# Reordered weight-combination pass with per-tile loads, per-tile semaphores and a second buffer pair for two of the four source tiles

A Trainium2 kernel in raw Bass for eight cores, reviewed for correctness before it was run.

## The reference

~~~python
import numpy as np
import jax
import jax.numpy as jnp
def _softmax(x, axis=-1):
    return jax.nn.softmax(x, axis=axis)
def _gelu(x):
    return jax.nn.gelu(x, approximate=True)
def _silu(x):
    return jax.nn.silu(x)
def _sigmoid(x):
    return jax.nn.sigmoid(x)
def _layernorm(x, axis=-1, eps=1e-5):
    m = jnp.mean(x, axis=axis, keepdims=True)
    v = jnp.var(x, axis=axis, keepdims=True)
    return (x - m) / jnp.sqrt(v + eps)
def _scatter_add(tgt, idx, src, axis=0):
    return tgt.at[idx].add(src)
def _segment_sum(src, seg, n):
    return jax.ops.segment_sum(src, seg, n)
kernel_name = 'mk_recurrent_d1_jaxref_2048_cbf732'
def setup_inputs(seed: int = 0):
    np.random.seed(seed)
    _w = jnp.asarray
    def _L0_attn_setup():
        import jax, jax.numpy as jnp
        import numpy as np
        D_MODEL = 2048
        NHEAD = 16
        LN_EPS = 1e-05
        key = jax.random.key(seed)
        ks = jax.random.split(key, 6)
        scale = 1.0 / np.sqrt(D_MODEL)
        return {'x': jax.random.normal(ks[0], (4, 4096, D_MODEL), dtype=jnp.float32), 'Wq': jax.random.normal(ks[1], (D_MODEL, D_MODEL), dtype=jnp.float32) * scale, 'Wv': jax.random.normal(ks[2], (D_MODEL, D_MODEL), dtype=jnp.float32) * scale, 'Wg': jax.random.normal(ks[3], (D_MODEL, D_MODEL), dtype=jnp.float32) * scale, 'Wo': jax.random.normal(ks[4], (D_MODEL, D_MODEL), dtype=jnp.float32) * scale, 'beta': jnp.full((NHEAD,), -0.2, dtype=jnp.float32), 'ln_g': jnp.ones((D_MODEL,), dtype=jnp.float32), 'ln_b': jnp.zeros((D_MODEL,), dtype=jnp.float32)}
    _L0_attn_in = _L0_attn_setup()
    def _L0_ffn_setup():
        import jax, jax.numpy as jnp
        import numpy as np
        DIM = 2048
        INNER = 4 * DIM
        EPS = 1e-05
        def simple_rms_norm(x):
            d = x.shape[-1]
            n = jnp.linalg.norm(x, axis=-1, keepdims=True)
            return x / jnp.maximum(n, 1e-12) * jnp.sqrt(jnp.asarray(d, x.dtype))
        def activation_quant(x):
            scale = 127.0 / jnp.clip(jnp.max(jnp.abs(x), axis=-1, keepdims=True), EPS)
            return jnp.clip(jnp.round(x * scale), -128, 127) / scale
        def weight_quant(w):
            scale = 1.0 / jnp.clip(jnp.mean(jnp.abs(w)), EPS)
            return jnp.clip(jnp.round(w * scale), -1, 1) / scale
        def ste(x, q):
            return x + jax.lax.stop_gradient(q - x)
        def bitlinear158(x, w):
            xn = simple_rms_norm(x)
            xq = ste(xn, activation_quant(xn))
            wq = ste(w, weight_quant(w))
            return jnp.einsum('bsi,oi->bso', xq, wq)
        key = jax.random.key(seed)
        k1, k2, k3 = jax.random.split(key, 3)
        x = jax.random.normal(k1, (4, 2048, DIM), dtype=jnp.float32)
        w1 = jax.random.normal(k2, (INNER, DIM), dtype=jnp.float32) * DIM ** (-0.5)
        w2 = jax.random.normal(k3, (DIM, INNER), dtype=jnp.float32) * INNER ** (-0.5)
        return {'x': x, 'w1': w1, 'w2': w2}
    _L0_ffn_in = _L0_ffn_setup()
    _d = {
        "L0_attn_x": _L0_attn_in["x"],
        "L0_attn_Wq": _L0_attn_in["Wq"],
        "L0_attn_Wv": _L0_attn_in["Wv"],
        "L0_attn_Wg": _L0_attn_in["Wg"],
        "L0_attn_Wo": _L0_attn_in["Wo"],
        "L0_attn_beta": _L0_attn_in["beta"],
        "L0_attn_ln_g": _L0_attn_in["ln_g"],
        "L0_attn_ln_b": _L0_attn_in["ln_b"],
        "L0_ffn_w1": _L0_ffn_in["w1"],
        "L0_ffn_w2": _L0_ffn_in["w2"],
    }
    _x0 = _d["L0_attn_x"]
    _d["L0_attn_x"] = jax.random.normal(jax.random.fold_in(jax.random.key(seed), 1), (2, 16384, 2048), dtype=_x0.dtype)
    del _x0
    return _d
def reference(L0_attn_x, L0_attn_Wq, L0_attn_Wv, L0_attn_Wg, L0_attn_Wo, L0_attn_beta, L0_attn_ln_g, L0_attn_ln_b, L0_ffn_w1, L0_ffn_w2):
    def _L0_attn_ref(x, Wq, Wv, Wg, Wo, beta, ln_g, ln_b):
        import jax, jax.numpy as jnp
        import numpy as np
        D_MODEL = 2048
        NHEAD = 16
        LN_EPS = 1e-05
        B, S, D = x.shape
        H = NHEAD
        Dh = D // H
        q = (x @ Wq).reshape(B, S, H, Dh)
        v = (x @ Wv).reshape(B, S, H, Dh)
        lam = jax.nn.sigmoid(beta)[None, :, None]
        v_t = jnp.moveaxis(v, 1, 0)
        def step(prev, vt):
            new = lam * prev + vt
            return (new, new)
        _, rest = jax.lax.scan(step, v_t[0], v_t[1:])
        states = jnp.concatenate([v_t[:1], rest], axis=0)
        states = jnp.moveaxis(states, 0, 1)
        y = (q * states).reshape(B, S, D)
        mu = jnp.mean(y, axis=-1, keepdims=True)
        var = jnp.var(y, axis=-1, keepdims=True)
        y = (y - mu) * jax.lax.rsqrt(var + LN_EPS) * ln_g + ln_b
        gate = jax.nn.silu(x @ Wg)
        y = y * gate
        return y @ Wo
    def _L0_ffn_ref(x, w1, w2):
        import jax, jax.numpy as jnp
        import numpy as np
        DIM = 2048
        INNER = 4 * DIM
        EPS = 1e-05
        def simple_rms_norm(x):
            d = x.shape[-1]
            n = jnp.linalg.norm(x, axis=-1, keepdims=True)
            return x / jnp.maximum(n, 1e-12) * jnp.sqrt(jnp.asarray(d, x.dtype))
        def activation_quant(x):
            scale = 127.0 / jnp.clip(jnp.max(jnp.abs(x), axis=-1, keepdims=True), EPS)
            return jnp.clip(jnp.round(x * scale), -128, 127) / scale
        def weight_quant(w):
            scale = 1.0 / jnp.clip(jnp.mean(jnp.abs(w)), EPS)
            return jnp.clip(jnp.round(w * scale), -1, 1) / scale
        def ste(x, q):
            return x + jax.lax.stop_gradient(q - x)
        def bitlinear158(x, w):
            xn = simple_rms_norm(x)
            xq = ste(xn, activation_quant(xn))
            wq = ste(w, weight_quant(w))
            return jnp.einsum('bsi,oi->bso', xq, wq)
        h = jax.nn.gelu(bitlinear158(x, w1), approximate=False)
        h = jax.nn.gelu(h, approximate=False)
        return bitlinear158(h, w2)
    x = L0_attn_x
    xn = _layernorm(x, axis=-1)
    s = _L0_attn_ref(xn, L0_attn_Wq, L0_attn_Wv, L0_attn_Wg, L0_attn_Wo, L0_attn_beta, L0_attn_ln_g, L0_attn_ln_b)
    g = _silu(_L0_ffn_ref(xn, L0_ffn_w1, L0_ffn_w2))
    x = x + s * g
    return x
~~~

## The kernel before

This version passed the check below.

Parts that the change does not touch are left out, as marked.

~~~python
import numpy as np
import ml_dtypes
import concourse.bass as bass
import concourse.mybir as mybir
from concourse.bass_utils import run_bass_kernel_spmd
from contextlib import ExitStack
F32 = mybir.dt.float32
BF16 = mybir.dt.bfloat16
FP8 = mybir.dt.float8e4
I32 = mybir.dt.int32
AF = mybir.ActivationFunctionType
ALU = mybir.AluOpType
AX = mybir.AxisListType
D = 2048
INNER = 8192
NCORE = 8
TOK = 4096
PREF = 12288
NPT = PREF // 128
NT = 512
LN_EPS = 1e-5
SQD = 45.254833995939045
SQI = 90.50966799187809
Q, GV, GG, GO = 0, 1, 2, 3
ABS_SHARE = {0: 24, 1: 90, 2: 100, 3: 42}
QUANT_SHARE = {0: 36, 1: 20, 2: 20, 3: 32, 4: 20}
EARLY = 8
NE = EARLY // 2
SPLIT = 5
EARLY_AT = (0, 4, 10)
HR = 64 + EARLY
# ... lines 32 to 45 left out
ABS_BASE = {0: 0, 1: 24, 2: 114, 3: 214}
QUANT_BASE = {0: 0, 1: 36, 2: 56, 3: 76, 4: 108}
# ... lines 48 to 51 left out
PREF_HOME = [0, 1, 2, 3, 0, 1, 2, 3, 0, 1, 2, 4, 0, 1, 2, 4, 0, 1, 4, 0, 1, 4, 0, 1]
# ... lines 53 to 69 left out
def ring_up(b, k):
    if b == 0:
        return 128 + k
    if k >= NE:
        return 192 + 88 * (b - 1) + k
    return 160 + k if b == 1 else 224 + 88 * (b - 2) + k
def ring_down(b, r):
    if b == 0:
        return 160 + NE + r
    return 224 + 88 * (b - 1) + (NE if b < 7 else 0) + r
PASSES = ("M2", "M5", "M4", "M3", "M1", "M6", "M7")
COMBO = {"M2": 0, "M5": 1, "M1": 2, "M6": 3, "M7": 4}
T_PAIR = {2: ((1, 0), (0, 0), -1), 3: ((0, 1), (1, 1), -1), 4: ((0, 0), (1, 1), 1),
          5: ((0, 0), (0, 1), 1), 6: ((1, 0), (1, 1), 1)}
W_PAIR = ((2, 3, 1), (0, 1, 1), (0, 3, 1), (2, 0, -1), (1, 3, -1))
QUADRANT = ((1, 0), (0, 1), (1, 1), (0, 0))
def half_of(n):
    return ((n, 0), (n, 1), (n - 32, 0), (n - 96, 1))[n // 32]
def quad_tile(qd, t):
    a, pz = divmod(qd, 2)
    return 8 * (pz + 2 * (t // 2)) + a + 4 * (t % 2)
QUADS = ((0,), (1, 2), (3, 4), (5,))
def q_row_step(blk):
    return 37 if blk == 1 else 12
def q_step(blk, k):
    return 39 + k * 21 // 15 if blk == 1 else 14 + k * 43 // 15
def combo_at(ic):
    for qd, first in ((6, 8), (7, 24)):
        if first <= ic < first + 14:
            return qd, range(20 * (ic - first) // 14, 20 * (ic - first + 1) // 14)
    return 7, range(0)
# ... lines 101 to 112 left out
def _program(nc, tables):
    def dt(name, shape, dtyp, kind):
        return nc.dram_tensor(name, shape, dtyp, kind=kind).ap()
# ... lines 116 to 127 left out
    out_d = dt("out", [8, 16, 128, NT], F32, "ExternalOutput")
    wq1_d = dt("wq1", [32, 128, 4096], FP8, "Internal")
    wq2_d = dt("wq2", [32, 128, 4096], FP8, "Internal")
    wqs_d = dt("wqs", [5, 8, 128, 4096], FP8, "Internal")
    s_d = dt("sT", [2, 16, 128, 2048], BF16, "Internal")
    with ExitStack() as ctx:
# ... lines 134 to 137 left out
        OX, OY, ORING, OZ = 0, 65536, 131072, 147456
        OXT, OROW, OMACC, OBG, OQST, OP, OSM = 163840, 172032, 176128, 178176, 194560, 198656, 206848
# ... lines 140 to 144 left out
        xs = [at(f"xs{i}", 2048, F32, OZ + 8192 * i if i < 2 else OY + 8192 * (i - 2)) for i in range(4)]
        xt = [at(f"xt{i}", 512, F32, OXT + 2048 * i) for i in range(4)]
        xti = [at(f"xti{i}", 512, I32, OXT + 2048 * i) for i in range(4)]
        meanb = at("meanb", 512, F32, OROW)
        rsb = at("rsb", 512, F32, OROW + 2048)
# ... lines 150 to 154 left out
        xsq = [at(f"xsq{i}", 512, F32, OQST + 2048 * i) for i in range(2)]
        qst = [at(f"qst{i}", 2048, FP8, OQST + 2048 * i) for i in range(2)]
        junk = at("junk", 2048, BF16, OP)
        zb = at("zb", 2048, BF16, OP + 4096)
# ... lines 159 to 162 left out
        sst = [at(f"sst{i}", 2048, BF16, OP + 4096 * i) for i in range(2)]
        wf = [at(f"wf{i}", 4096, FP8, ORING + 4096 * i) for i in range(4)]
        xq = [at(f"xq{i}", 8192, BF16, OX + 16384 * i) for i in range(2)]
        ut = [at(f"ut{i}", 512, F32, OX + 32768 + 2048 * i) for i in range(2)]
        g1 = [at(f"g1{i}", 512, F32, OX + 36864 + 2048 * i) for i in range(2)]
        hsq = [at(f"hsq{i}", 512, F32, OX + 40960 + 2048 * i) for i in range(2)]
        qi = [at(f"qi{i}", 512, I32, OX + 45056 + 2048 * i) for i in range(2)]
        vt = [at(f"vt{i}", 512, F32, OX + 49152 + 2048 * i) for i in range(2)]
        sg = [at(f"sg{i}", 512, F32, OX + 53248 + 2048 * i) for i in range(2)]
        sin = [at(f"sin{i}", 512, BF16, OX + 57344 + 1024 * i) for i in range(4)]
        e1b = [at(f"e1b{i}", 512, F32, OX + 61440 + 2048 * i) for i in range(2)]
        hx = at("hx", 4096, BF16, OBG)
        qh = [at(f"qh{i}", 256, I32, OX + 45056 + 1024 * i) for i in range(4)]
        m2 = [at(f"m2{i}", 2048, F32, OX + 16384 * i) for i in range(2)]
        m5 = [at(f"m5{i}", 2048, F32, OX + 16384 * i + 8192) for i in range(2)]
        c11 = at("c11", 2048, F32, OXT)
        tops = at("tops", 4096, BF16, OBG + 8192)
        sg4 = [at(f"sg4{i}", 512, F32, OX + 53248 + 2048 * i if i < 2 else OQST + 2048 * (i - 2)) for i in range(4)]
        tin = [at(f"tin{i}", 4096, FP8, OX + 4096 * i) for i in range(4)]
        cout = [at(f"cout{i}", 4096, FP8, o) for i, o in enumerate((OBG + 8192, OBG + 12288, OQST, OZ))]
        alb = at("alb", 512, F32, OZ + 4096)
        e2b = at("e2b", 512, F32, OZ + 6144)
        hmax = [at(f"hmax{i}", 512, F32, OZ + 8192 + 2048 * i) for i in range(2)]
        hsum = [at(f"hsum{i}", 512, F32, OZ + 12288 + 2048 * i) for i in range(2)]
        xres = [at(f"xres{i}", 512, F32, OP + 2048 * i) for i in range(4)]
        def small(name, width, dtyp=F32):
            size = {F32: 4, BF16: 2}[dtyp]
            t = at(name, width, dtyp, OSM + spot[0])
            spot[0] += (width * size + 31) // 32 * 32
            return t
        ident = small("identsb", 128)
        ones = small("ones", 128)
        id16 = small("id16sb", 16, BF16)
        iota = small("iota", 1)
        beta = small("beta", 16)
# ... lines 198 to 205 left out
        MEAN = small("MEAN", 32)
        VAR = small("VAR", 32)
        RS = small("RS", 32)
        AQ = small("AQ", 32)
# ... lines 210 to 222 left out
        BASE = [small(f"BASE{i}", 64, BF16) for i in range(2)]
# ... lines 224 to 228 left out
        ps = [ctx.enter_context(nc.psum_tensor(f"ps{i}", [128, 512], F32)) for i in range(8)]
        def tally(name):
            return Tally(ctx.enter_context(nc.semaphore(name)), tables.setdefault(name, {}))
        T = tally("t_done")
        V = tally("v_done")
        S = tally("s_done")
        CL = tally("consts_loaded")
        XS = [tally(f"x_loaded{i}") for i in range(4)]
        XT = [tally(f"xt_loaded{i}") for i in range(4)]
        XP = [tally(f"xq_loaded{i}") for i in range(4)]
        P = tally("p_done")
        PF = [[tally(f"pref_loaded{h}{j}") for j in range(4)] for h in range(5)]
        BG = [tally(f"bg_loaded{i}") for i in range(4)]
        RG = [tally(f"ring_loaded{i}") for i in range(4)]
        RF = [tally(f"wq_loaded{i}") for i in range(4)]
        QS = [tally(f"quant_stored{i}") for i in range(2)]
        SS = [tally(f"s_stored{i}") for i in range(2)]
        XR = [tally(f"res_loaded{i}") for i in range(4)]
        SI = [tally(f"s_loaded{i}") for i in range(4)]
        OS = [tally(f"out_stored{i}") for i in range(4)]
        CI = [tally(f"quad_loaded{i}") for i in range(4)]
        CS = [tally(f"combo_stored{i}") for i in range(4)]
        def xn_at(c, n):
            return xn[:, 2048 * c + 512 * n:2048 * c + 512 * n + 512]
        def y_at(c, n):
            return y[:, 2048 * c + 512 * n:2048 * c + 512 * n + 512]
        def tok(t, n):
            return t[:, 512 * n:512 * n + 512]
        def h_at(b, ic):
            i = (64 * b + ic) % HR
            return y[:, 512 * i:512 * i + 512] if i < 64 else hx[:, 512 * (i - 64):512 * (i - 64) + 512]
        def up_bank(blk, ic):
            return ic % 4 if ic >= EARLY and blk < 2 else 4 + ic % 4
        def t_at(t):
            return tops[:, 256 * (t % 16):256 * (t % 16) + 256]
        def unit(dram, blk, u):
            hi, th = QUADRANT[u // 4]
            oc = 8 * hi + 2 * (u % 4)
            return dram[blk, oc:oc + 2, :, 256 * th:256 * th + 256].rearrange("o p t -> p o t")
        def two(ap):
            return ap.rearrange("p (o t) -> p o t", o=2)
        def e2_half(th):
            return e2b[:, 256 * th:256 * th + 256].rearrange("p (o t) -> p o t", o=1).broadcast_to([128, 2, 256])
        def bg_src(g):
            i, hh = g // 2, g % 2
            if i < 64:
                return w1_d[i, :, 1024 * hh:1024 * hh + 1024]
            return w2_d[(i - 64) // 2, :, 2048 * (i % 2) + 1024 * hh:2048 * (i % 2) + 1024 * hh + 1024]
        def quant_dst(j):
            dst = wq1_d if j < 64 else wq2_d
            return dst[(j % 64) // 2, :, 2048 * (j % 2):2048 * (j % 2) + 2048]
        def macc_of(n):
# ... lines 281 to 288 left out
        def sync(b):
            def load_x(n, m):
                i = 4 * n + m
                if n == 4 and m < 2:
                    b.wait_ge(V.sem, V.at("yg", 0, 63))
                elif i >= 4:
                    b.wait_ge(V.sem, V.at("xst", i - 4 if i < 6 else i - 2))
                r = 512 * n + 128 * m
# ... lines 297 to 312 left out
            def load_bg(g, k):
                if g < 4:
                    b.wait_ge(T.sem, T.at("pz", 22))
                elif g < 260:
                    b.wait_ge(S.sem, S.at("abs", g - 4))
                else:
                    b.wait_ge(V.sem, V.at("qf", g - 4))
                b.dma_start(out=bg[g % 4][:, :], in_=bg_src(k)).then_inc(BG[g % 4].sem, BG[g % 4].up("bg", g, k=16))
            def store_quant(j):
                b.wait_ge(V.sem, V.at("quant", j))
                b.dma_start(out=quant_dst(j), in_=qst[j % 2][:, :]).then_inc(QS[j % 2].sem, QS[j % 2].up("q", j, k=16))
            def load_pair(j):
                if j >= 2:
# ... lines 326 to 333 left out
            for n in range(4):
                for c in range(16):
                    load_xt(n, c)
                    if n < 3 and c in (1, 2, 5, 8):
                        load_x(n + 1, (1, 2, 5, 8).index(c))
            for s in range(48, 64):
                for g in abs_share(0, s):
# ... lines 341 to 352 left out
            for st in range(4):
                for s in range(64):
                    for j in quant_steps(st, s):
                        load_pair(QUANT_BASE[st] + j)
                    if st == GO and s % 2 == 1:
                        load_xq(s // 32, (s // 2) % 16)
            b.wait_ge(QS[0].sem, QS[0].at("q", 62))
            b.wait_ge(QS[1].sem, QS[1].at("q", 63))
            def load_ring(r, src):
                b.wait_ge(T.sem, T.at("blk", r - 4))
                b.dma_start(out=wf[r % 4][:, :], in_=src).then_inc(RF[r % 4].sem, RF[r % 4].up("w", r, k=16))
            for blk in range(8):
# ... lines 365 to 370 left out
                    store_quant(126)
                    store_quant(127)
                if blk < 7:
                    for k in range(NE):
                        load_ring(ring_up(blk + 1, k), wq1_d[k])
                if blk == 0:
                    for i in range(2):
                        b.wait_ge(QS[i].sem, QS[i].at("q", 126 + i))
                if blk == 0:
                    for r in range(32):
                        load_ring(ring_down(0, r), wq2_d[r])
                for r in range(56 if blk else 0):
                    m, qd = PASSES[r // 8], r % 8
                    if m in COMBO:
                        if blk == 1:
                            i = (5 * qd + COMBO[m]) % 4
                            b.wait_ge(CS[i].sem, CS[i].at("c", qd, COMBO[m]))
                        load_ring(ring_down(blk, r), wqs_d[COMBO[m], qd])
                    else:
                        load_ring(ring_down(blk, r), wq2_d[quad_tile(qd, 3 if m == "M4" else 0)])
            for i in range(4):
                b.wait_ge(OS[i].sem, OS[i].at("o", 7, 12 + i))
        def pool(b):
            def load_w(hf, st, c):
                r = ring_attn(hf, st, c)
                if r >= 4:
                    b.wait_ge(T.sem, T.at("blk", r - 4))
                b.dma_start(out=wr[r % 4][:, :], in_=W_d[st][c]).then_inc(RG[r % 4].sem, RG[r % 4].up("w", r, k=16))
            def load_pref(g):
                old = home_before(g)
                if old >= 0:
                    b.wait_ge(T.sem, T.at("pz", old))
                elif PREF_HOME[g] == 4:
                    b.wait_ge(V.sem, V.at("xst", 15))
                for i in range(4 * g, 4 * g + 4):
# ... lines 406 to 413 left out
            def add_sum(hf, s):
# ... lines 415 to 418 left out
                else:
                    b.wait_ge(P.sem, P.at("sumy", hf, s - 4))
                    b.tensor_tensor(tok(sumy, n), tok(sumy, n), y_at(c, n), ALU.add).then_inc(P.sem, P.up("sumy", hf, s))
            def add_square(hf, s):
                c, n = divmod(s, 4)
                b.wait_ge(S.sem, S.at("ysq", hf, s))
                if s >= 8:
                    b.wait_ge(P.sem, P.at("sumq", hf, s - 4))
                b.tensor_tensor(tok(sumq, n), tok(sumq, n), sqt[s % 2][:, :], ALU.add).then_inc(P.sem, P.up("sumq", hf, s))
            b.wait_ge(XS[3].sem, XS[3].at("x", 3))
            load_pref(0)
# ... lines 430 to 465 left out
            for i in range(2):
                b.wait_ge(SS[i].sem, SS[i].at("s", 1, 14 + i))
            def load_xq(blk, c):
                i = 128 + 16 * blk + c
                b.wait_ge(V.sem, V.at("xqi", i - 4))
                b.wait_ge(S.sem, S.at("xq", i - 4))
                b.dma_start(out=xt[i % 4][:, :], in_=xT_d[blk, c]).then_inc(XP[i % 4].sem, XP[i % 4].up("xt", i, k=16))
            def add_h(ic):
                b.wait_ge(S.sem, S.at("hsq", ic))
                if ic == 0:
                    b.tensor_copy(hsum[0][:, :], hsq[ic % 2][:, :]).then_inc(P.sem, P.up("hsum", ic))
                else:
                    b.wait_ge(P.sem, P.at("hsum", ic - 1))
                    b.tensor_tensor(hsum[0][:, :], hsum[0][:, :], hsq[ic % 2][:, :], ALU.add
                                    ).then_inc(P.sem, P.up("hsum", ic))
            def load_quad(qd):
                for t in range(4):
                    if qd == 0:
                        b.wait_ge(T.sem, T.at("up", 0, 63))
                        for i in range(2):
                            b.wait_ge(QS[i].sem, QS[i].at("q", 126 + i))
                    else:
                        b.wait_ge(V.sem, V.at("combo", qd - 1, 4))
                    b.dma_start(out=tin[t][:, :], in_=wq2_d[quad_tile(qd, t)]).then_inc(CI[t].sem, CI[t].up("t", qd, k=16))
            def store_combo(qd, i):
                k = (5 * qd + i) % 4
                b.wait_ge(V.sem, V.at("combo", qd, i))
                b.dma_start(out=wqs_d[i, qd], in_=cout[k][:, :]).then_inc(CS[k].sem, CS[k].up("c", qd, i, k=16))
            def load_units(blk, x):
                for j in range(4):
                    u = 4 * x + j
                    b.wait_ge(OS[j].sem, OS[j].n)
                    b.dma_start(out=two(xres[j][:, :]), in_=unit(xT_d, blk, u)).then_inc(XR[j].sem, XR[j].up("x", blk, u, k=16))
                    hi, th = QUADRANT[x]
                    oc, t0 = 8 * hi + 2 * j, 512 * (blk % 4) + 256 * th
                    b.dma_start(out=two(sin[j][:, :]), in_=s_d[blk // 4, oc:oc + 2, :, t0:t0 + 256].rearrange("o p t -> p o t")
                                ).then_inc(SI[j].sem, SI[j].up("s", blk, u, k=16))
            def finish(blk, u):
                j = u % 4
                t = sg4[j if blk else j % 2]
                b.wait_ge(S.sem, S.at("silu", blk, u))
                b.wait_ge(SI[j].sem, SI[j].at("s", blk, u))
                b.tensor_tensor(t[:, :], t[:, :], sin[j][:, :], ALU.mult).then_inc(P.sem, P.up("gs", blk, u))
                b.wait_ge(XR[j].sem, XR[j].at("x", blk, u))
                b.wait_ge(P.sem, P.at("gs", blk, u))
                b.tensor_tensor(xres[j][:, :], xres[j][:, :], t[:, :], ALU.add).then_inc(P.sem, P.up("fin", blk, u))
            def store_unit(blk, u):
                j = u % 4
                b.wait_ge(P.sem, P.at("fin", blk, u))
                b.dma_start(out=unit(out_d, blk, u), in_=two(xres[j][:, :])).then_inc(OS[j].sem, OS[j].up("o", blk, u, k=16))
            def load_next(blk, ic):
                if 0 <= ic - q_row_step(blk) + 3 < 4:
                    load_xq(blk + 1, ic - q_row_step(blk) + 3)
                for k in range(12):
                    if q_step(blk, k) + 1 == ic:
                        load_xq(blk + 1, k + 4)
            for ic in range(64):
                add_h(ic)
            load_quad(0)
            for pz in range(4):
                for j in range(4):
                    oc = 4 * pz + j
                    if pz > 0:
                        b.wait_ge(OS[j].sem, OS[j].n)
                    b.dma_start(out=xres[j][:, :], in_=xT_d[0, oc]).then_inc(XR[j].sem, XR[j].up("x", 0, oc, k=16))
                    b.dma_start(out=sin[j][:, :], in_=s_d[0, oc, :, 0:512]).then_inc(SI[j].sem, SI[j].up("s", 0, oc, k=16))
                for qd in QUADS[pz]:
                    for i in range(5):
                        store_combo(qd, i)
                    load_quad(qd + 1)
                for j in range(4):
                    oc = 4 * pz + j
                    finish(0, oc)
                    b.wait_ge(P.sem, P.at("fin", 0, oc))
                    b.dma_start(out=out_d[0, oc], in_=xres[j][:, :]).then_inc(OS[j].sem, OS[j].up("o", 0, oc, k=16))
            for blk in range(1, 8):
                for ic in range(EARLY, 64):
                    if blk == 1:
                        qd, pieces = combo_at(ic)
                        for piece in pieces:
                            if piece % 4 == 3:
                                store_combo(qd, piece // 4)
                            if (qd, piece) == (6, 19):
                                load_quad(7)
                    if blk < 7:
                        load_next(blk, ic)
                for x in range(4):
                    load_units(blk, x)
                    for j in range(4):
                        finish(blk, 4 * x + j)
                        store_unit(blk, 4 * x + j)
        def vector(b):
            def own():
                b.wait_ge(V.sem, V.n)
            b.memset(ones[:, :], 1.0).then_inc(V.sem, V.up())
            b.memset(cons[:, 0:1], LN_EPS).then_inc(V.sem, V.up())
            b.memset(cons[:, 1:2], 0.0).then_inc(V.sem, V.up("init"))
            def x_sub(n, m):
                i = 4 * n + m
# ... lines 565 to 597 left out
            def x_chunk(n, c):
# ... lines 599 to 601 left out
                own()
                b.tensor_tensor(t[:, :], t[:, :], meanb[:, :], ALU.subtract).then_inc(V.sem, V.up("xc", i))
                if c > 0:
                    x_max(n, c - 1)
                if c == 15:
                    x_max(n, c)
            def refine(f):
# ... lines 609 to 612 left out
                own()
                b.scalar_tensor_tensor(f[:, 8:16], f[:, 8:16], 0.5, f[:, 16:24], ALU.mult, ALU.add).then_inc(V.sem, V.up())
            def x_final(n, bank):
                cc = slice(4 * n, 4 * n + 4)
                b.wait_ge(T.sem, T.at("mtr", n))
                own()
                b.reduce_max(fx[:, 0:4], ps[bank][:, :].rearrange("p (m f) -> p m f", m=4), AX.X
                             ).then_inc(V.sem, V.up("xmx", n))
                b.tensor_tensor(fx[:, 4:8], RS[:, cc], RS[:, cc], ALU.mult).then_inc(V.sem, V.up())
                own()
                b.scalar_tensor_tensor(fx[:, 4:8], VAR[:, cc], float(D), fx[:, 4:8], ALU.mult, ALU.mult
                                       ).then_inc(V.sem, V.up())
                own()
# ... lines 626 to 634 left out
                own()
                b.tensor_tensor(fx[:, 20:24], fx[:, 8:12], RS[:, cc], ALU.mult).then_inc(V.sem, V.up())
                own()
                b.tensor_tensor(fx[:, 20:24], fx[:, 20:24], fx[:, 16:20], ALU.mult).then_inc(V.sem, V.up())
# ... lines 639 to 641 left out
                b.reciprocal(fx[:, 0:4], fx[:, 20:24]).then_inc(V.sem, V.up())
                b.tensor_scalar(E1[:, cc], fx[:, 20:24], 1.0 / 127.0, None, ALU.mult).then_inc(V.sem, V.up())
                own()
                b.scalar_tensor_tensor(fx[:, 0:4], fx[:, 16:20], 127.0, fx[:, 0:4], ALU.mult, ALU.mult
                                       ).then_inc(V.sem, V.up())
                own()
                b.tensor_tensor(AQ[:, cc], fx[:, 0:4], RS[:, cc], ALU.mult).then_inc(V.sem, V.up("xfin", n))
            def pref_expc(g):
                p = g % 2
# ... lines 651 to 653 left out
                for jj in range(4):
                    b.scalar_tensor_tensor(expc[p][:, 16 * jj:16 * jj + 16], lnl[:, :],
                                           float(128 * (NPT - 1 - 4 * g - jj)), expb[:, :], ALU.mult, ALU.add
                                           ).then_inc(V.sem, V.up("expc", g))
            def pref_stats(g, jj):
# ... lines 659 to 668 left out
            def pref_var(g):
# ... lines 670 to 675 left out
                own()
                b.tensor_tensor(pvar[p][:, 2:4], ptm[:, 2:4], ptm[:, 0:2], ALU.subtract).then_inc(V.sem, V.up("pvar", g))
            def pref_bias(g):
                b.wait_ge(S.sem, S.at("pln", g))
                b.tensor_scalar(pbias[g % 2][:, :], pln[g % 2][:, :], -0.5, None, ALU.mult).then_inc(V.sem, V.up("pbias", g))
            def pref_part(k, q):
                if q == 0:
                    if k > 0:
                        pref_var(k - 1)
                    if k < 24:
                        pref_expc(k)
                elif q == 1:
                    if k > 0:
                        pref_bias(k - 1)
                    if k < 24:
                        pref_stats(k, 0)
                elif q == 3 and k < 24:
                    pref_stats(k, 1)
            def q_rows(blk, banks):
# ... lines 695 to 698 left out
            def q_chunk(blk, c):
                i = 128 + 16 * blk + c
                X = XT[i % 4] if blk < 2 else XP[i % 4]
                b.wait_ge(X.sem, X.at("xt", i))
                own()
                b.tensor_tensor(xt[i % 4][:, :], xt[i % 4][:, :], meanb[:, :], ALU.subtract).then_inc(V.sem, V.up())
                own()
                b.tensor_tensor(xti[i % 4][:, :], xt[i % 4][:, :], rsb[:, :], ALU.mult).then_inc(V.sem, V.up("xqi", i))
# ... lines 707 to 713 left out
            for n in range(4):
                x_rows(n, (2, 3))
                for c in range(16):
                    x_chunk(n, c)
                    if n < 3 and c in (1, 4, 7, 10):
                        x_sub(n + 1, (1, 4, 7, 10).index(c))
                    if c < 15:
                        pref_part(3 * n + c // 5, c % 5)
# ... lines 722 to 739 left out
            for k in range(4):
                b.tensor_scalar(zb[0:16, 512 * k:512 * k + 512], ps[4 + k][0:16, :], zsum[0:16, 4:5], None, ALU.subtract
                                ).then_inc(V.sem, V.up("zb"))
            b.wait_ge(T.sem, T.at("ztr"))
            b.tensor_copy(zT[:, :], ps[7][:, 0:256]).then_inc(V.sem, V.up("zT"))
            def quant_pair(j):
                for hh in range(2):
                    g = 256 + 2 * j + hh
                    b.wait_ge(S.sem, S.at("qs", g))
                    if hh == 0 and j >= 2:
                        b.wait_ge(QS[j % 2].sem, QS[j % 2].at("q", j - 2))
                    b.tensor_scalar(qst[j % 2][:, 1024 * hh:1024 * hh + 1024], bgi[g % 4][:, :], 1.0, -1.0,
                                    ALU.min, ALU.max, saturate=False).then_inc(V.sem, V.up("qf", g))
# ... lines 753 to 756 left out
            for hf in range(2):
# ... lines 758 to 774 left out
                for s, (c, n) in enumerate(steps(hf, GV)):
# ... lines 776 to 784 left out
                    b.tensor_tensor_scan(St[s % 2][:, :], lam[:, c:c + 1].broadcast_to([128, 512]), ps[s % 4][:, :],
                                         carry[:, c:c + 1] if n == 0 else St[(s - 1) % 2][:, 511:512],
                                         ALU.mult, ALU.add).then_inc(V.sem, V.up("scan", hf, s))
                    b.wait_ge(V.sem, V.at("scan", hf, s))
                    b.tensor_tensor(y_at(c, n), St[s % 2][:, :], y_at(c, n), ALU.mult).then_inc(V.sem, V.up("y", hf, s))
# ... lines 790 to 799 left out
                for n in range(4):
# ... lines 801 to 804 left out
                    b.scalar_tensor_tensor(tok(sumq, n), ps[4 + n][:, :], 1.0 / D, nrmt[n % 2][:, :],
                                           ALU.mult, ALU.subtract).then_inc(V.sem, V.up())
                    own()
                    b.tensor_scalar(tok(sumq, n), tok(sumq, n), 0.0, None, ALU.max).then_inc(V.sem, V.up("yvar", hf, n))
                def gated(s):
# ... lines 810 to 812 left out
                    b.scalar_tensor_tensor(y_at(c1, n1), nrmt[s % 2][:, :], lnb[:, c1:c1 + 1], gate[s % 4][:, :],
                                           ALU.add, ALU.mult).then_inc(V.sem, V.up("yg", hf, s))
                for s, (c, n) in enumerate(steps(hf, GG)):
                    own()
                    b.tensor_tensor(nrmt[s % 2][:, :], y_at(c, n), tok(sumy, n), ALU.subtract
                                    ).then_inc(V.sem, V.up("nrm1", hf, s))
                    if s > 0:
# ... lines 820 to 858 left out
            def up_stats(blk, ic):
# ... lines 860 to 868 left out
                if blk > 0 and ic == 0:
                    b.tensor_copy(hsum[p][:, :], hsq[i % 2][:, :]).then_inc(V.sem, V.up("acc", blk, ic))
                elif blk > 0:
                    b.tensor_tensor(hsum[p][:, :], hsum[p][:, :], hsq[i % 2][:, :], ALU.add
                                    ).then_inc(V.sem, V.up("acc", blk, ic))
            def down_evac(blk, pz):
                def scale(j):
                    b.wait_ge(T.sem, T.at("down", blk, pz))
                    if 4 * pz + j >= 2:
                        b.wait_ge(S.sem, S.at("silu", blk, 4 * pz + j - 2))
                    own()
                    b.tensor_tensor(vt[j % 2][:, :], ps[4 * (pz % 2) + j][:, :], e2b[:, :], ALU.mult
                                    ).then_inc(V.sem, V.up("v", blk, 4 * pz + j))
                for j in range(4):
                    scale(j)
            def combo(qd, piece):
                i, q = divmod(piece, 4)
                k = (5 * qd + i) % 4
                ta, tb, sign = W_PAIR[i]
                cc = slice(1024 * q, 1024 * q + 1024)
                if i == 0 and q == 0:
                    for t in range(4):
                        b.wait_ge(CI[t].sem, CI[t].at("t", qd))
                if q == 0:
                    if 5 * qd + i >= 4:
                        b.wait_ge(CS[k].sem, CS[k].at("c", (5 * qd + i - 4) // 5, (5 * qd + i - 4) % 5))
                    elif qd + i == 0:
                        for h in range(2):
                            b.wait_ge(QS[h].sem, QS[h].at("q", 126 + h))
                b.tensor_tensor(cout[k][:, cc], tin[ta][:, cc], tin[tb][:, cc], ALU.add if sign > 0 else ALU.subtract,
                                saturate=False).then_inc(V.sem, V.up("combo", qd, i))
            def q_half(blk, n):
                kc, th = half_of(n)
                if n >= 4:
                    b.wait_ge(S.sem, S.at("hq", blk, n - 4))
                b.tensor_tensor(qh[n % 4][:, :], h_at(blk, kc)[:, 256 * th:256 * th + 256], alb[:, 256 * th:256 * th + 256],
                                ALU.mult).then_inc(V.sem, V.up("qi", blk, n))
            def t_ops(blk, p, k0, k1):
                (ha, ta, sign), (hb, tb) = (T_PAIR[p][0] + (T_PAIR[p][2],)), T_PAIR[p][1]
                for kc in range(k0, k1):
                    t = 32 * (p - 2) + kc
                    b.wait_ge(S.sem, S.at("hq", blk, {2: 64 + kc, 3: 96 + kc}.get(p, 127)))
                    if t >= 16:
                        p0, a0 = 2 + (t - 16) // 32, (t - 16) % 32 // 8
                        b.wait_ge(T.sem, T.at("blk", ring_down(blk, 8 * p0 + 2 * a0 + 1)))
                    b.tensor_tensor(t_at(t), h_at(blk, 32 * ha + kc)[:, 256 * ta:256 * ta + 256],
                                    h_at(blk, 32 * hb + kc)[:, 256 * tb:256 * tb + 256],
                                    ALU.add if sign > 0 else ALU.subtract).then_inc(V.sem, V.up("t", blk, p, kc))
            def part(t, i):
                return t[:, 512 * i:512 * i + 512]
            def out_unit(blk, u, x, y):
                if u >= 2:
                    b.wait_ge(S.sem, S.at("silu", blk, u - 2))
                else:
                    b.wait_ge(S.sem, S.at("silu", blk - 1, 14 + u))
                b.tensor_tensor(vt[u % 2][:, :], x, y, ALU.add).then_inc(V.sem, V.up("sum", blk, u))
                b.wait_ge(V.sem, V.at("sum", blk, u))
                b.tensor_tensor(two(vt[u % 2][:, :]), two(vt[u % 2][:, :]), e2_half(QUADRANT[u // 4][1]), ALU.mult
                                ).then_inc(V.sem, V.up("v", blk, u))
            def down_fast(blk):
                d, e = m2[blk % 2], m5[blk % 2]
                for n in range(96):
                    if blk < 7 and n in EARLY_AT:
                        ic = SPLIT + EARLY_AT.index(n)
                        up_scale(blk + 1, ic)
                        up_stats(blk + 1, ic - 2)
# ... lines 935 to 939 left out
                if blk == 1:
                    for k in range(4):
                        b.wait_ge(CS[k].sem, CS[k].n)
                t_ops(blk, 2, 0, 16)
                for n in range(96, 104):
# ... lines 945 to 954 left out
                for i in range(4):
                    b.tensor_tensor(part(c11, i), ps[i][:, :], part(e, i), ALU.subtract).then_inc(V.sem, V.up())
                    out_unit(blk, i, ps[i][:, :], part(d, i))
                V.mark("c21", blk)
# ... lines 959 to 961 left out
                for i in range(4):
                    b.tensor_tensor(part(d, i), ps[4 + i][:, :], part(d, i), ALU.subtract).then_inc(V.sem, V.up())
                    out_unit(blk, 4 + i, ps[4 + i][:, :], part(e, i))
                V.mark("c12", blk)
# ... lines 966 to 968 left out
                for i in range(4):
                    b.tensor_tensor(part(d, i), part(d, i), ps[i][:, :], ALU.add).then_inc(V.sem, V.up())
                    b.tensor_tensor(part(c11, i), part(c11, i), ps[i][:, :], ALU.add).then_inc(V.sem, V.up("m1", blk))
                t_ops(blk, 5, 16, 32)
                t_ops(blk, 6, 0, 16)
# ... lines 974 to 981 left out
            for blk in range(8):
                for ic in range(EARLY if blk else 0, 64):
# ... lines 984 to 988 left out
                    if blk == 1:
                        qd, pieces = combo_at(ic)
                        for piece in pieces:
                            combo(qd, piece)
                    if 1 <= blk < 7:
                        if ic == q_row_step(blk) + 1:
# ... lines 995 to 1038 left out
                for kc in range(0 if blk else 64):
                    if kc in EARLY_AT:
                        ic = SPLIT + EARLY_AT.index(kc)
                        up_scale(1, ic)
                        up_stats(1, ic - 2)
# ... lines 1044 to 1050 left out
                for pz in range(0 if blk else 4):
                    for qd in QUADS[pz]:
                        for piece in range(20):
                            combo(qd, piece)
                    down_evac(0, pz)
        def scalar(b):
# ... lines 1057 to 1102 left out
            def pref_part(k, q):
                if q == 0 and k > 0:
                    pref_ln(k - 1)
                elif q == 1 and k > 0:
                    pref_base(k - 1)
                if k < 24:
                    pref_pass(k, q)
            def evac(hf, st, s, c, n, bank):
                b.wait_ge(T.sem, T.at("mm", hf, st, s))
                if st == Q:
                    if hf == 1 and s == 0:
                        b.wait_ge(T.sem, T.at("mm", 0, GO, 63))
                    b.activation(y_at(c, n), ps[bank][:, :], AF.Copy).then_inc(S.sem, S.up("ev", hf, st, s))
                elif st == GG:
                    if s >= 4:
                        b.wait_ge(V.sem, V.at("yg", hf, s - 4))
                    elif s == 0:
                        b.wait_ge(V.sem, V.at("kept", hf, 15))
                    b.activation(gate[s % 4][:, :], ps[bank][:, :], AF.Silu).then_inc(S.sem, S.up("ev", hf, st, s))
# ... lines 1122 to 1576 left out
def _blocks(W):
    K, M = W.shape
# ... lines 1579 to 1613 left out
~~~

## The change

The five fp8 weight combinations of each quad are computed in a new order, `W_ORDER = (1, 4, 0, 2, 3)`, so that source tiles 1 and 3 are finished with early and can be reloaded for the next quad while the remaining combinations run. Tiles 0 and 2 are needed to the end, so quads 1, 3 and 5 keep them in a second pair of buffers, `tin_b`, laid over the idle `xt` area. Each combination waits only for its own two tiles, and the DRAM rows of `wqs_d` keep their meaning. The aim is to hide the quad loads behind the vector work in block 0's down pass.

~~~diff
--- before.py
+++ after.py
@@ -81,8 +81,9 @@
 COMBO = {"M2": 0, "M5": 1, "M1": 2, "M6": 3, "M7": 4}
 T_PAIR = {2: ((1, 0), (0, 0), -1), 3: ((0, 1), (1, 1), -1), 4: ((0, 0), (1, 1), 1),
           5: ((0, 0), (0, 1), 1), 6: ((1, 0), (1, 1), 1)}
 W_PAIR = ((2, 3, 1), (0, 1, 1), (0, 3, 1), (2, 0, -1), (1, 3, -1))
+W_ORDER = (1, 4, 0, 2, 3)
 QUADRANT = ((1, 0), (0, 1), (1, 1), (0, 0))
 def half_of(n):
     return ((n, 0), (n, 1), (n - 32, 0), (n - 96, 1))[n // 32]
 def quad_tile(qd, t):
@@ -178,8 +179,9 @@
         c11 = at("c11", 2048, F32, OXT)
         tops = at("tops", 4096, BF16, OBG + 8192)
         sg4 = [at(f"sg4{i}", 512, F32, OX + 53248 + 2048 * i if i < 2 else OQST + 2048 * (i - 2)) for i in range(4)]
         tin = [at(f"tin{i}", 4096, FP8, OX + 4096 * i) for i in range(4)]
+        tin_b = {0: at("tinb0", 4096, FP8, OXT), 2: at("tinb2", 4096, FP8, OXT + 4096)}
         cout = [at(f"cout{i}", 4096, FP8, o) for i, o in enumerate((OBG + 8192, OBG + 12288, OQST, OZ))]
         alb = at("alb", 512, F32, OZ + 4096)
         e2b = at("e2b", 512, F32, OZ + 6144)
         hmax = [at(f"hmax{i}", 512, F32, OZ + 8192 + 2048 * i) for i in range(2)]
@@ -245,9 +247,9 @@
         SS = [tally(f"s_stored{i}") for i in range(2)]
         XR = [tally(f"res_loaded{i}") for i in range(4)]
         SI = [tally(f"s_loaded{i}") for i in range(4)]
         OS = [tally(f"out_stored{i}") for i in range(4)]
-        CI = [tally(f"quad_loaded{i}") for i in range(4)]
+        CI = [tally(f"quad_loaded{i}") for i in range(6)]
         CS = [tally(f"combo_stored{i}") for i in range(4)]
         def xn_at(c, n):
             return xn[:, 2048 * c + 512 * n:2048 * c + 512 * n + 512]
         def y_at(c, n):
@@ -258,8 +260,12 @@
             i = (64 * b + ic) % HR
             return y[:, 512 * i:512 * i + 512] if i < 64 else hx[:, 512 * (i - 64):512 * (i - 64) + 512]
         def up_bank(blk, ic):
             return ic % 4 if ic >= EARLY and blk < 2 else 4 + ic % 4
+        def tin_of(qd, t):
+            return tin_b[t] if t in (0, 2) and qd in (1, 3, 5) else tin[t]
+        def quad_sem(qd, t):
+            return CI[4 + t // 2] if t in (0, 2) and qd in (1, 3, 5) else CI[t]
         def t_at(t):
             return tops[:, 256 * (t % 16):256 * (t % 16) + 256]
         def unit(dram, blk, u):
             hi, th = QUADRANT[u // 4]
@@ -382,10 +388,11 @@
                 for r in range(56 if blk else 0):
                     m, qd = PASSES[r // 8], r % 8
                     if m in COMBO:
                         if blk == 1:
-                            i = (5 * qd + COMBO[m]) % 4
-                            b.wait_ge(CS[i].sem, CS[i].at("c", qd, COMBO[m]))
+                            i = W_ORDER.index(COMBO[m])
+                            k = (5 * qd + i) % 4
+                            b.wait_ge(CS[k].sem, CS[k].at("c", qd, i))
                         load_ring(ring_down(blk, r), wqs_d[COMBO[m], qd])
                     else:
                         load_ring(ring_down(blk, r), wq2_d[quad_tile(qd, 3 if m == "M4" else 0)])
             for i in range(4):
@@ -477,21 +484,31 @@
                 else:
                     b.wait_ge(P.sem, P.at("hsum", ic - 1))
                     b.tensor_tensor(hsum[0][:, :], hsum[0][:, :], hsq[ic % 2][:, :], ALU.add
                                     ).then_inc(P.sem, P.up("hsum", ic))
-            def load_quad(qd):
-                for t in range(4):
-                    if qd == 0:
-                        b.wait_ge(T.sem, T.at("up", 0, 63))
-                        for i in range(2):
-                            b.wait_ge(QS[i].sem, QS[i].at("q", 126 + i))
-                    else:
-                        b.wait_ge(V.sem, V.at("combo", qd - 1, 4))
-                    b.dma_start(out=tin[t][:, :], in_=wq2_d[quad_tile(qd, t)]).then_inc(CI[t].sem, CI[t].up("t", qd, k=16))
+            def load_tile(qd, t):
+                if qd == 0:
+                    b.wait_ge(T.sem, T.at("up", 0, 63))
+                    for i in range(2):
+                        b.wait_ge(QS[i].sem, QS[i].at("q", 126 + i))
+                elif qd == 7:
+                    b.wait_ge(V.sem, V.at("combo", 6, 4))
+                elif t in (1, 3):
+                    b.wait_ge(V.sem, V.at("combo", qd - 1, t))
+                elif qd > 1:
+                    b.wait_ge(V.sem, V.at("combo", qd - 2, 4))
+                b.dma_start(out=tin_of(qd, t)[:, :], in_=wq2_d[quad_tile(qd, t)]).then_inc(quad_sem(qd, t).sem, quad_sem(qd, t).up("t", qd, k=16))
+            def quad_io(qd):
+                for t in (0, 2):
+                    load_tile(qd + 1, t)
+                for i in range(5):
+                    store_combo(qd, i)
+                    if i in (1, 3):
+                        load_tile(qd + 1, i)
             def store_combo(qd, i):
                 k = (5 * qd + i) % 4
                 b.wait_ge(V.sem, V.at("combo", qd, i))
-                b.dma_start(out=wqs_d[i, qd], in_=cout[k][:, :]).then_inc(CS[k].sem, CS[k].up("c", qd, i, k=16))
+                b.dma_start(out=wqs_d[W_ORDER[i], qd], in_=cout[k][:, :]).then_inc(CS[k].sem, CS[k].up("c", qd, i, k=16))
             def load_units(blk, x):
                 for j in range(4):
                     u = 4 * x + j
                     b.wait_ge(OS[j].sem, OS[j].n)
@@ -520,20 +537,19 @@
                     if q_step(blk, k) + 1 == ic:
                         load_xq(blk + 1, k + 4)
             for ic in range(64):
                 add_h(ic)
-            load_quad(0)
+            for t in (0, 1, 3, 2):
+                load_tile(0, t)
             for pz in range(4):
                 for j in range(4):
                     oc = 4 * pz + j
                     if pz > 0:
                         b.wait_ge(OS[j].sem, OS[j].n)
                     b.dma_start(out=xres[j][:, :], in_=xT_d[0, oc]).then_inc(XR[j].sem, XR[j].up("x", 0, oc, k=16))
                     b.dma_start(out=sin[j][:, :], in_=s_d[0, oc, :, 0:512]).then_inc(SI[j].sem, SI[j].up("s", 0, oc, k=16))
                 for qd in QUADS[pz]:
-                    for i in range(5):
-                        store_combo(qd, i)
-                    load_quad(qd + 1)
+                    quad_io(qd)
                 for j in range(4):
                     oc = 4 * pz + j
                     finish(0, oc)
                     b.wait_ge(P.sem, P.at("fin", 0, oc))
@@ -545,9 +561,10 @@
                         for piece in pieces:
                             if piece % 4 == 3:
                                 store_combo(qd, piece // 4)
                             if (qd, piece) == (6, 19):
-                                load_quad(7)
+                                for t in range(4):
+                                    load_tile(7, t)
                     if blk < 7:
                         load_next(blk, ic)
                 for x in range(4):
                     load_units(blk, x)
@@ -883,20 +900,19 @@
                     scale(j)
             def combo(qd, piece):
                 i, q = divmod(piece, 4)
                 k = (5 * qd + i) % 4
-                ta, tb, sign = W_PAIR[i]
+                ta, tb, sign = W_PAIR[W_ORDER[i]]
                 cc = slice(1024 * q, 1024 * q + 1024)
-                if i == 0 and q == 0:
-                    for t in range(4):
-                        b.wait_ge(CI[t].sem, CI[t].at("t", qd))
                 if q == 0:
+                    for t in (ta, tb):
+                        b.wait_ge(quad_sem(qd, t).sem, quad_sem(qd, t).at("t", qd))
                     if 5 * qd + i >= 4:
                         b.wait_ge(CS[k].sem, CS[k].at("c", (5 * qd + i - 4) // 5, (5 * qd + i - 4) % 5))
                     elif qd + i == 0:
                         for h in range(2):
                             b.wait_ge(QS[h].sem, QS[h].at("q", 126 + h))
-                b.tensor_tensor(cout[k][:, cc], tin[ta][:, cc], tin[tb][:, cc], ALU.add if sign > 0 else ALU.subtract,
+                b.tensor_tensor(cout[k][:, cc], tin_of(qd, ta)[:, cc], tin_of(qd, tb)[:, cc], ALU.add if sign > 0 else ALU.subtract,
                                 saturate=False).then_inc(V.sem, V.up("combo", qd, i))
             def q_half(blk, n):
                 kc, th = half_of(n)
                 if n >= 4:
~~~

## The check

The check is the build for the chip, then a run in the instruction-level simulator with its race detector on. The run must end, and the outputs must be finite and agree with the reference within bounds. The ways it can end:

A. it passes
B. a data race: two accesses to the same memory (SBUF, PSUM or DRAM) that nothing orders, a PSUM bank conflict among them
C. a semaphore race: a wait that different increments can meet, or an increment or clear that is not ordered with a wait and can change what the wait sees
D. deadlock or hang: instructions wait on each other for ever, whether the build finds the cycle, the simulator stops, or the run times out
E. NaN or inf turns up in an output or on the way
F. wrong values: finite, but they differ from the reference by more than the check allows
G. a read of memory that was never written or still holds another tile's data, or an access out of bounds
H. the build refuses the kernel: no space, an operand or instruction that the hardware rules do not allow, or a check of the builder such as low-precision accumulation
I. the chip stops the program with an error

## The review, before the run

**Overlay of `tin_b` (least trusted).** The pair sits at `OXT` and `OXT + 4096`, 4096 bytes each. It ends at 172032, which is exactly `OROW`, so `meanb` is untouched. The same bytes hold `xt`, `xti` and `c11`.

- First write: `load_tile(1, 0)` and `load_tile(1, 2)` have no wait of their own. On the pool queue they follow `add_h(63)`, which waits for S at `"hsq", 63`, and `load_tile(0, t)`, which waits for `T.at("up", 0, 63)`.
- The last earlier users are the x chunks 128 to 159. Sync loads these during the GO stage with `load_xq(s // 32, (s // 2) % 16)`, before any block 0 ring load. The scalar reads of `xti` should therefore precede `hsq` 63 on S. The scalar body is not shown, so this rests on visible structure: the vector prepares later blocks only under `1 <= blk < 7`.
- Next reuse: pool's `load_xq(2, 0)` comes at block 1, `ic` = 34. Quad 5 is the last `tin_b` user. `quad_io(5)` has already waited for `combo(5, 4)` on the same queue. Quads 6 and 7 use plain `tin`. `c11` is written only from block 1's down pass.

**Reload against last read.** The order gives pairs (0,1), (1,3), (2,3), (0,3), (2,0).

- Tile 1 is last read at i=1 and tile 3 at i=3. `V.at("combo", qd - 1, t)` uses t as that index, which matches both. Four pieces share each key, and the old `store_combo` already relied on `at` giving the last.
- Tiles 0 and 2 are last read at i=4. Quads 2, 4 and 6 reuse `tin` after `combo(qd - 2, 4)`. Quads 3 and 5 reuse `tin_b` after the same rule.
- Quad 7 returns to `tin`, last read by quad 6, and waits for `combo(6, 4)` on all four tiles.

**Load semaphores.** `CI[0]` and `CI[2]` carry quads 0, 2, 4, 6, 7 (16 to 80). `CI[4]` and `CI[5]` carry 1, 3, 5 (16 to 48). `CI[1]` and `CI[3]` carry all eight (to 128).

- Every combination waits at q == 0 for both of its tiles through the same `quad_sem`, so the keys agree.
- A second DMA on one semaphore is issued only after a combination that had waited for the first. No wait can be met by another transfer's increments. For example, `CI[1]` for quad 1 follows `combo(0, 1)`, and nothing later waits for its old value.
- Two more semaphores bring the total to 75, below the 256 on the core, of which some are reserved.

**Output ring and DRAM rows.** `k = (5 * qd + i) % 4` is unchanged as a sequence. The wait for the store four combinations back is unchanged too. The vector computes `W_PAIR[W_ORDER[i]]`, pool stores to `wqs_d[W_ORDER[i], qd]`, and sync inverts with `W_ORDER.index(COMBO[m])`. M2 maps to i=2, M5 to 0, M1 to 3, M6 to 4 and M7 to 1. Each ring load thus waits for the store that wrote its row.

**Deadlock.** In `quad_io` each tile 1 or 3 load comes after a `store_combo` that already waited for the same combination. The tile 0 and 2 loads wait for a quad already stored. The vector's next quad needs only loads issued in the previous `quad_io`, before `finish`. Sync's M2 load for quad 7 now needs combination 2 rather than 0. That is done by `ic` = 32 of block 1's up pass, long before the down pass needs it.

**Other overlays.** `tin` lies over `xq[0]`. Quad 7 still ends at `ic` = 37, before the q chunks of block 2 start at 39, and its combinations between them wait for all four tiles. `cout` addresses and their guards are unchanged.

**Numerics and build.** The operand values are small integers with sums in -2..2, so they are exact in fp8. Shapes, dtypes and start partitions are as before. `store_combo` is defined after `quad_io` but before any call. Tensor names are distinct.

No PSUM access changes. What remains is the unseen scalar code and any unseen reader of `OXT`.

A 0.90, B 0.05, C 0.01, D 0.01, E 0.005, F 0.015, G 0.003, H 0.005, I 0.002.

Forecast: A

## The result

The version passed the check. It also gave the right result on a Trainium2 chip.

## Which parts matter

Each of these was run through the same check:

- the change without its part at lines 887 to 898 (from `ta, tb, sign = W_PAIR[i]`) of the kernel before: failed with a data race ("RaceCondition: Single-core race (core 0) / WRITE(tin1_153) without proper synchronization with prior op READ(tin1_153) which is DVE instruction #2356, but this WRITE is only synchronized with DVE instructions through #2347. The current op is SDMA packets on SWDGE queue 0 (qPoolDynamic) engines 0,1,2,3,4,5,6,7,8,9,10,11,12,13,14,15 (#272 on engine 0). / Prior Instruction I-12391 : DVE TensorTensor out=[dt.float8e4@cout0_158_set:[[4096, 128], [1, 1024]]] in=[dt.float8e4@tin1_153_set:[[4096, 128], [1, 1024]], dt.float8e4@tin3_155_set:[[4096, 128], [1, 1024]")

## Why

**Tile 1 and 3 reloads.** `load_tile` waits with `b.wait_ge(V.sem, V.at("combo", qd - 1, t))`, so the tile number doubles as a combination index.
- That is right because `W_ORDER = (1, 4, 0, 2, 3)` makes the pairs (0,1), (1,3), (2,3), (0,3), (2,0). Tile 1 is last read at i=1 and tile 3 at i=3.
- The run with the body of `combo` left as before decides this. The old body uses `W_PAIR[i]`: (2,3), (0,1), (0,3), (2,0), (1,3). Tile 1 is then read again at i=4, but pool still reloads it after i=1.
- The detector reports a write to `tin1_153` against DVE instruction #2356, a read of tin1 and tin3 into `cout0`, ordered only through #2347. Among old-order combinations only i=4 reads that pair.
- `k = (5 * qd + i) % 4` gives cout 0 at i=4 for quads 0 and 4, and quad 0 comes first.
- With four instructions per combination, the first piece of i=4 comes 9 after the last piece of i=1, and 2356 − 2347 = 9. This fits if waits are not counted as DVE instructions.

**Tiles 0 and 2.** Both are last read at i=4, so reloading them early in one buffer would race.
- `tin_of` sends quads 1, 3 and 5 to `tin_b`. The reload waits for `V.at("combo", qd - 2, 4)`, the last combination of the previous user of that buffer.
- Quad 7 returns to `tin` directly after quad 6, so it has its own branch, `V.at("combo", 6, 4)`. The ordinary rule would name quad 5 for tiles 0 and 2, which does not cover quad 6's reads. As placed, though, the loads follow `store_combo(6, 4)` on pool's queue, which already waits for the same combination, so the explicit wait repeats an order that exists (a version without it was not run).

**Separate semaphores for `tin_b`.** `load_tile(1, 0)` has no wait of its own and can be issued while quad 0's tile 0 is still loading.
- On one shared `CI[0]`, a wait for 16 could be met by a mix of both transfers' increments. The Trainium skill's "DMA: Bandwidth & Descriptors" describes this hazard.
- `quad_sem` gives quads 1, 3 and 5 `CI[4]` and `CI[5]`, which prevents it. A version sharing the semaphore was not run.

**The overlay at `OXT`.** `tin_b` covers 163840 to 172032, ending exactly at `OROW`.
- Pool issues the first write after its waits for `S.at("hsq", ic)` and `T.at("up", 0, 63)`.
- The next x load, `load_xq(2, 0)`, follows `store_combo(5, 4)` on the same queue, which waited for the last read of quad 5.
- The scalar reads of `xti` are not printed. The detector found no unordered access there in the passing run.

**DRAM rows.** Vector uses `W_PAIR[W_ORDER[i]]`, pool stores to `wqs_d[W_ORDER[i], qd]`, and sync inverts the order with `W_ORDER.index(COMBO[m])`. Had sync kept `COMBO[m]` as the key, M2 would have waited for combination 0 while loading a row stored at combination 2 (not run).

**Not settled.** The failing run reverted the whole body of `combo`: order, buffer choice and waits together. It stops at the order, so it says nothing separate about `tin_of`, `quad_sem` or the per-tile waits in that body. Nothing shown measures whether the loads are better hidden.

## On a chip

The version did run on a Trainium2 chip and gave the right result, so agreement of values is not left open for that run. The order between pool's DMA writes and the vector reads rests on semaphores visible in the code, and the Trainium skill's "DMA: Bandwidth & Descriptors" says data has landed only once the full increment has arrived. Speed on the chip is not shown.

## The review in hindsight

The review was right. The deciding step was to write out the five pairs under `W_ORDER` and set each tile's last read against its reload: "Tile 1 is last read at i=1 and tile 3 at i=3. `V.at("combo", qd - 1, t)` uses t as that index, which matches both." The run with the old `combo` body breaks exactly that match and fails with a race on `tin1`.

It ranked the `OXT` overlay as the least trusted place because the scalar body is not printed. That was a fair reason, and the passing run closed it. It also noted that quad 7 returns to `tin` right after quad 6 and waits for `combo(6, 4)`, and it checked that all three engines translate combination numbers the same way.

One reason was left unsaid. "A second DMA on one semaphore is issued only after a combination that had waited for the first" holds as written and is what makes the counts safe. The review did not add that it holds because the `tin_b` loads have their own semaphores, since `load_tile(1, 0)` has no wait of its own.

## What to carry to other kernels

When a reload is released by one step of a sequence, list every read of that buffer in the order the consumer now performs them and check that the release follows the last one. A consumer order and the producer's release points form one contract: the run here that kept the new releases with the old `combo` body failed with a data race. When a second buffer lets two loads be in flight together and each is waited for on its own, check that they do not share a semaphore, since partial increments of one transfer can fill the other's count.
